# A change to a kernel

A Trainium2 kernel in raw Bass. Each change is traced through the code before it is run; then its result is given, and at the end why.

## The inputs

The reference program's inputs, by name, type and shape:

~~~text
L0_attn_x: float32 [4, 512, 128]
L0_attn_wq: float32 [128, 128]
L0_attn_wk: float32 [128, 128]
L0_attn_wv: float32 [128, 128]
L0_attn_wgq: float32 [128, 64]
L0_attn_wgk: float32 [128, 64]
L0_attn_wgv: float32 [128, 64]
L0_attn_r_out_w: float32 [64, 128]
L0_attn_gate_local_w: float32 [16, 8]
L0_attn_gate_remote_w: float32 [16, 8]
L0_attn_w_out: float32 [128, 128]
L0_ffn_w_gate: float32 [352, 128]
L0_ffn_w_up: float32 [352, 128]
L0_ffn_w_down: float32 [128, 352]
L1_attn_w_q: float32 [128, 1024]
L1_attn_w_k: float32 [128, 1024]
L1_attn_w_v: float32 [128, 1024]
L1_attn_w_u: float32 [1024, 128]
L1_attn_b_u: float32 [128]
L1_ffn_w1_w: float32 [512, 128]
L1_ffn_w1_s: float32 [512]
L1_ffn_w2_w: float32 [512, 128]
L1_ffn_w2_s: float32 [512]
L1_ffn_h1_w: float32 [512, 512]
L1_ffn_h1_s: float32 [512]
L1_ffn_h2_w: float32 [512, 512]
L1_ffn_h2_s: float32 [512]
L1_ffn_w3_w: float32 [128, 512]
L1_ffn_w3_s: float32 [128]
L2_attn_Wqkv: float32 [128, 384]
L2_attn_Wproj: float32 [128, 128]
L2_attn_lambda_q1: float32 [64]
L2_attn_lambda_k1: float32 [64]
L2_attn_lambda_q2: float32 [64]
L2_attn_lambda_k2: float32 [64]
L2_ffn_Wqkv: float32 [6, 128, 3072]
L2_ffn_q_scale: float32 [6, 64]
L2_ffn_k_scale: float32 [6, 64]
L2_ffn_Wo: float32 [6, 1024, 128]
L2_ffn_ln_g: float32 [6, 128]
L2_ffn_ln_b: float32 [6, 128]
L2_ffn_W1: float32 [6, 128, 682]
L2_ffn_b1: float32 [6, 682]
L2_ffn_W2: float32 [6, 341, 128]
L2_ffn_b2: float32 [6, 128]
L3_attn_A: float32 [128, 16, 16]
L3_attn_Bp: float32 [128, 16]
L3_attn_Cp: float32 [128, 16]
L3_attn_Dp: float32 [128]
L3_attn_Wg: float32 [128, 128]
L3_attn_bg: float32 [128]
L3_attn_gamma: float32 [128]
L3_attn_beta: float32 [128]
L3_ffn_wqkv: float32 [2, 128, 1536]
L3_ffn_q_scale: float32 [2, 64]
L3_ffn_k_scale: float32 [2, 64]
L3_ffn_wo: float32 [2, 512, 128]
L3_ffn_ln_g: float32 [2, 128]
L3_ffn_ln_b: float32 [2, 128]
L3_ffn_w1: float32 [2, 128, 682]
L3_ffn_b1: float32 [2, 682]
L3_ffn_w2: float32 [2, 341, 128]
L3_ffn_b2: float32 [2, 128]
~~~

## The kernel

This version passes the check below. Parts that the changes do not touch are left out, as marked.

~~~python
from contextlib import ExitStack
import numpy as np
import concourse.bass as bass
from concourse import mybir
ALU = mybir.AluOpType
ACT = mybir.ActivationFunctionType
F32 = mybir.dt.float32
BF16 = mybir.dt.bfloat16
U32 = mybir.dt.uint32
X = mybir.AxisListType.X
P = 128
BATCH, SEQ, DIM = 4, 512, 128
TILES = BATCH * SEQ // P
TPB = SEQ // P
LN_EPS = 1e-5
# ... lines 16 to 18 left out
        self.sem = stage.sem(name)
        self.per = per
    def at(self, it, k=1):
        return it * self.per + k
# ... lines 23 to 33 left out
        for sem in sems:
            self.nc.sync.sem_clear(sem)
        self.nc.all_engine_barrier()
    def sb(self, name, shape, dt=F32):
        return self.ctx.enter_context(self.nc.sbuf_tensor(f"{self.name}_{name}", shape, dt))
    def bank(self, name, shape=(P, 512), dt=F32):
        return self.ctx.enter_context(self.nc.psum_tensor(f"{self.name}_{name}", list(shape), dt))
    def sem(self, name):
        sem = self.ctx.enter_context(self.nc.semaphore(f"{self.name}_{name}"))
        self.sems.append(sem)
        return sem
    def event(self, name, per=1):
        e = Event(self, name, per)
        self.events.append(e)
        return e
    def restart(self):
        self.clear([e.sem for e in self.events])
def spread(ap, axis, n):
    a = ap.unsqueeze(axis)
    shape = list(a.shape)
    shape[axis] = n
    return a.to_broadcast(shape)
def load_inputs(nc, g, dram):
    with Stage(nc, "load") as st:
        loaded = st.sem("loaded")
# ... lines 59 to 61 left out
            def _(pool):
                pool.memset(g["half"][:, :], -0.5).then_inc(halved, 1)
            @block.sync
            def _(sp):
                sp.dma_start(g["x"][:, :, :], dram["L0_attn_x"].rearrange("b (t p) c -> p (b t) c", p=P)).then_inc(loaded, 16)
                sp.dma_start(g["ident"][:, :], dram["c_ident"]).then_inc(loaded, 16)
                sp.dma_start(g["identb"][:, :], dram["c_identb"]).then_inc(loaded, 16)
                sp.wait_ge(loaded, 3 * 16)
def layer_norm(nc, g, name):
    x, xn, xnT, ident = g["x"], g["xn"], g["xnT"], g["ident"]
    with Stage(nc, name) as st:
        stats = st.sb("stats", [P, TPB, 6])
        mv = st.sb("mv", [P, TPB, 2])
        vare = st.sb("vare", [P, TPB])
        rstd = st.sb("rstd", [P, TPB])
        staged = st.sb("staged", [P, TPB, P])
        turned = st.bank("turned")
        stepped = st.event("stepped", 5)
        rooted = st.event("rooted", 1)
# ... lines 81 to 98 left out
                def _(pool):
                    for t in range(TPB):
                        pool.wait_ge(stepped.sem, stepped.at(t, 3))
                        pool.tensor_tensor(rstd[:, t:t + 1], vare[:, t:t + 1], g["half"][:, 0:1], ALU.pow).then_inc(rooted.sem, 1)
                @block.tensor
                def _(pe):
                    for t in range(TPB):
                        pe.wait_ge(stepped.sem, stepped.at(t, 5))
                        pe.transpose(turned[:, t * P:(t + 1) * P], staged[:, t, :], ident[:, :]).then_inc(turned_up.sem, 1)
                @block.scalar
                def _(act):
                    act.wait_ge(turned_up.sem, TPB)
                    act.activation(xnT[:, bass.ds(b * SEQ, SEQ)], turned[:, :], ACT.Copy)
# ... lines 112 to 119 left out
            def _(act):
                act.activation(u[:, :, :], u[:, :, :], ACT.Silu).then_inc(gated, 1)
            @block.vector
            def _(v):
                v.wait_ge(gated, 1)
                v.tensor_tensor(s[:, :, :], s[:, :, :], u[:, :, :], ALU.mult).then_inc(product, 1)
                v.wait_ge(product, 1)
                v.tensor_tensor(x[:, :, :], x[:, :, :], s[:, :, :], ALU.add)
# ... lines 128 to 132 left out
            def _(sp):
                sp.dma_start(out.rearrange("b (t p) c -> p (b t) c", p=P), g["x"][:, :, :]).then_inc(stored, 16)
                sp.wait_ge(stored, 16)
def transformer(nc, g, dram, name, depth, heads, window, hid, wqkv, qs, ks, wo, ln_g, ln_b, w1, b1, w2, b2):
    HD = 64
    INNER = heads * HD
    NG = heads // 8
# ... lines 140 to 147 left out
    NT = depth * TILES
    ND = 3 if window < HD else 2
    xnT, u, ident, identb = g["xnT"], g["u"], g["ident"], g["identb"]
# ... lines 151 to 154 left out
        part = lambda s, k: (s - k) // NG - 1 if (s - k) % NG == 0 and 0 <= (s - k) // NG - 1 < NT else None
# ... lines 156 to 159 left out
    for now, turn, ahead, tail, ffn, last in slots():
        for kind, n in (("q", ahead), ("k", ahead), ("v", ahead)):
            if n is not None:
                wa_job[kind, n] = len(wa_job)
        for kind, n in (("p0", now), ("p1", now), ("gate", ffn), ("up", ffn), ("q", turn), ("k", turn), ("o", now)):
# ... lines 165 to 184 left out
        plain = st.sb("plain", [P, TILES, P])
# ... lines 186 to 202 left out
        stats = st.sb("stats", [P, 6])
        mv = st.sb("mv", [P, 2])
        vare = st.sb("vare", [P, 1])
        rstd = st.sb("rstd", [P, 1])
        ln = st.sb("ln", [P, 2, DIM])
# ... lines 208 to 212 left out
        T = st.bank("T", [P, 2, 512])
        S = st.bank("S", [P, 2, 512])
# ... lines 215 to 241 left out
        y_up = st.event("y_up")
# ... lines 243 to 245 left out
        rooted = st.event("rooted")
# ... lines 247 to 314 left out
                            pool.tensor_tensor(inv[:, n % 2, r, :], ssq[:, n % 2, r, :], g["half"][:, 0:8], ALU.pow).then_inc(inved.sem, 1)
                    if tail is not None:
                        pool.wait_ge(lnd.sem, lnd.at(tail, 3))
                        pool.tensor_tensor(rstd[:, :], vare[:, :], g["half"][:, 0:1], ALU.pow).then_inc(rooted.sem, 1)
# ... lines 319 to 330 left out
                def claim(kind, n):
                    if n:
                        if kind == "v":
                            pe.wait_ge(v_in.sem, v_in.at(n - 1))
                        else:
                            pe.wait_ge(normed.sem, normed.at(n - 1, 1 if kind == "q" else 2))
                    return wa[:, wa_job[kind, n] % 3, :]
# ... lines 338 to 481 left out
                def square(kind, n):
                    r = 0 if kind == "q" else 1
                    act.wait_ge(wa_up.sem, wa_up.at(wa_job[kind, n]))
                    if n:
                        act.wait_ge(summed.sem, summed.at(n - 1, r + 1))
                    act.activation(sq[:, r].rearrange("p h d -> p (h d)"), wa[:, wa_job[kind, n] % 3, :], ACT.Square).then_inc(squared.sem, 1)
# ... lines 488 to 619 left out
            def _(act):
                act.activation(plain[0:64, :, :].rearrange("p t k -> p (t k)").rearrange("p (b s) -> p b s", b=BATCH), resid[0:64, :, 0:SEQ], ACT.Copy).then_inc(plained, 1)
                for k in range(BATCH):
                    act.wait_ge(back_up, k + 1)
                    act.activation(u[:, TPB * k:TPB * k + TPB, :].rearrange("p t c -> p (t c)"), (wa[:, 0], wa[:, 1], T[:, 0], T[:, 1])[k], ACT.Copy)
            @block.vector
            def _(v):
                v.tensor_copy(plain[64:P, :, :].rearrange("p t k -> p (t k)").rearrange("p (b s) -> p b s", b=BATCH), resid[64:P, :, 1:SEQ + 1]).then_inc(plained, 1)
            @block.tensor
            def _(pe):
                pe.wait_ge(plained, 2)
                for k in range(BATCH):
                    bank = (wa[:, 0], wa[:, 1], T[:, 0], T[:, 1])[k]
                    for i in range(TPB):
                        m = pe.transpose(bank[:, i * P:(i + 1) * P], plain[:, TPB * k + i, :], ident[:, :])
                    m.then_inc(back_up, 1)
def attention0(nc, g, d):
    H, HD, LH, WIN, LAT = 16, 8, 8, 32, 64
    G, LG = H // 4, LH // 4
    CHUNK = SEQ // LAT
    BLK = 64
    SPAN = WIN + BLK
# ... lines 642 to 646 left out
    s, ident, xnT = g["s"], g["ident"], g["xnT"]
    with Stage(nc, "a0") as st:
# ... lines 649 to 687 left out
        A = st.bank("A", [P, 2, 512])
        B = st.bank("B", [P, 2, 512])
        EF = st.bank("EF", [P, 2, 512])
        T = st.bank("T", [P, 2, 512])
        banks = [r[:, i, :] for r in (A, B, EF, T) for i in range(2)]
        loaded = st.sem("loaded")
# ... lines 694 to 760 left out
            def _(act):
                act.wait_ge(logit_up, 1)
                act.activation(gates[:, :, :, :].rearrange("p t a h -> p (t a h)"), banks[0], ACT.Sigmoid)
                act.wait_ge(lat_up, 1)
                act.wait_ge(zeroed, 7)
                act.activation(gk[:, :, :].rearrange("p c n -> p (c n)"), banks[1], ACT.Identity, bias=kone[:, 0:1], scale=1.0 / CHUNK)
# ... lines 767 to 776 left out
        for half in range(HALVES):
# ... lines 778 to 1144 left out
def ffn0(nc, g, d):
    HID, BL = 352, 16
    HC = [(c, min(P, HID - c)) for c in range(0, HID, P)]
    u, ident, xn = g["u"], g["ident"], g["xn"]
    MAXN = TPB * HID
    with Stage(nc, "f0") as st:
# ... lines 1151 to 1154 left out
        src = st.sb("src", [P, MAXN])
# ... lines 1156 to 1159 left out
        scale = st.sb("scale", [P, MAXN // BL])
# ... lines 1161 to 1164 left out
        bank = [st.bank(f"bank{i}") for i in range(8)]
        loaded = st.sem("loaded")
        zeroed = st.sem("zeroed")
        STEPS = 14
        def round_fp4(v, stepped, base, signed, sign_at, n):
# ... lines 1170 to 1173 left out
            def step(m):
                nonlocal k
                k += 1
                m.then_inc(stepped.sem, 1)
                v.wait_ge(stepped.sem, k)
# ... lines 1179 to 1192 left out
        stepped = st.event("stepped")
        staged = st.event("staged")
        signed = st.event("signed")
        turned = st.event("turned")
# ... lines 1197 to 1200 left out
            def _(pool):
                pool.memset(wgu[:, :, :, :], 0.0).then_inc(zeroed, 1)
# ... lines 1203 to 1212 left out
            def _(v):
                v.wait_ge(loaded, 5 * 16)
                v.wait_ge(zeroed, 1)
                v.tensor_copy(src[:, 0:NW], wgu[:, :, :, :].rearrange("p a c n -> p (a c n)")).then_inc(staged.sem, 1)
                v.tensor_copy(src[:, NW:NW + HID], wd[:, :]).then_inc(staged.sem, 1)
                v.wait_ge(staged.sem, 2)
                round_fp4(v, stepped, 0, signed, 2, NW + HID)
# ... lines 1220 to 1249 left out
        y_up = st.event("y_up")
# ... lines 1251 to 1309 left out
def attention1(nc, g, d):
    H, HD = 16, 64
    PAIRS = H // 2
# ... lines 1313 to 1317 left out
    s, ident, xnT = g["s"], g["ident"], g["xnT"]
    with Stage(nc, "a1") as st:
# ... lines 1320 to 1335 left out
        R = st.sb("R", [P, 2, SEQ])
        oT = st.sb("oT", [P, 2, SEQ])
        A = st.bank("A", [P, 4, 512])
        T = st.bank("T", [P, 2, 512])
        O = st.bank("O")
        Y = st.bank("Y")
        loaded = st.sem("loaded")
        order, jobs, job_of = [], [], {}
# ... lines 1344 to 1364 left out
        for job in order:
# ... lines 1366 to 1383 left out
        y_up = st.event("y_up")
        y_in = st.event("y_in")
        with nc.Block() as block:
# ... lines 1387 to 1397 left out
            def _(pe):
                def claim(job):
# ... lines 1400 to 1410 left out
                def project(kind, n):
                    bank = claim((kind, n, 0))
                    if kind == "v":
                        half, t = divmod(n % PAIRS, TPB)
# ... lines 1415 to 1463 left out
                def out(n):
# ... lines 1465 to 1468 left out
                    for t in range(TPB):
                        m = pe.matmul(Y[:, t * P:(t + 1) * P], oT[:, n % 2, t * P:(t + 1) * P], wu[:, c, :], start=(c == 0 and t == 0), stop=(c == PAIRS - 1),
                                      skip_group_check=True)
# ... lines 1472 to 1488 left out
            def _(act):
                def exps(n, t):
# ... lines 1491 to 1494 left out
                    for h in range(2):
                        act.activation(p[:, n % 2, h, AT[t]:AT[t] + (t + 1) * P], A[:, 2 * (t % 2) + h, 0:(t + 1) * P], ACT.Exp,
                                       bias=nmax[:, n % 2, t, h:h + 1], accum_out=den[:, n % 2, t, h:h + 1]).then_inc(exped.sem, 1)
                def turned(n, i):
# ... lines 1499 to 1505 left out
                for n in range(-4, UNITS + 4):
# ... lines 1507 to 1529 left out
                    if 0 <= n + 4 < UNITS:
                        b, i = divmod(n + 4, PAIRS)
                        half, t = divmod(i, TPB)
# ... lines 1533 to 1538 left out
            def _(pool):
                for n in range(UNITS):
                    pool.wait_ge(recip.sem, n + 1)
                    if n >= 2:
                        pool.wait_ge(T_up.sem, job_of["R", n - 2, 0] + 1)
                    pool.tensor_copy(rep[:, n % 2, :, :, :].rearrange("p t h e -> p (t h) e"),
                                     spread(rden[:, n % 2, :, :].rearrange("p t h -> p (t h)"), 2, HD)).then_inc(spread_in.sem, 1)
            @block.vector
            def _(v):
# ... lines 1548 to 1552 left out
                def turned(n, i):
# ... lines 1554 to 1592 left out
def ffn1(nc, g, d):
    HID, C = 512, 4
    u, xnT = g["u"], g["xnT"]
    with Stage(nc, "f1") as st:
# ... lines 1597 to 1607 left out
        bank = [st.bank(f"bank{i}") for i in range(8)]
        loaded = st.sem("loaded")
# ... lines 1610 to 1617 left out
        y_up = st.event("y_up", TPB)
# ... lines 1619 to 1634 left out
                def _(pool):
                    pool.tensor_copy(xb[:, :], xnT[:, bass.ds(b * SEQ, SEQ)]).then_inc(xb_in.sem, 1)
# ... lines 1637 to 1676 left out
def attention2(nc, g, d):
# ... lines 1678 to 1688 left out
    s, ident, identb, xnT, att = g["s"], g["ident"], g["identb"], g["xnT"], g["u"]
    with Stage(nc, "a2") as st:
# ... lines 1691 to 1714 left out
        A = st.bank("A", [P, 4, 512])
        B = st.bank("B", [P, 4, 512])
        banks = [A[:, i, :] for i in range(4)] + [B[:, i, :] for i in range(4)]
        loaded = st.sem("loaded")
# ... lines 1719 to 1768 left out
            def _(act):
                for n in range(KR):
                    act.wait_ge(v_proj, n + 1)
                    act.activation(vT.rearrange("p (t r) -> p t r", r=KR)[:, :, n], banks[n], ACT.Copy).then_inc(vg_in, 1)
                act.wait_ge(lamd, 2)
                act.activation(lexp[:, :], lsum[:, :], ACT.Exp).then_inc(lamx, 1)
# ... lines 1775 to 1790 left out
        for half in range(HALVES):
# ... lines 1792 to 1796 left out
            with nc.Block() as block:
# ... lines 1798 to 1820 left out
                def _(act):
                    for n in range(0, NF, 2):
                        act.wait_ge(filled.sem, n + 1)
                        dst, src = place(n)
# ... lines 1825 to 1828 left out
                        else:
                            act.activation(dst, src, ACT.Identity, bias=kone[:, 0:1]).then_inc(even_in.sem, 1)
                @block.vector
                def _(v):
                    for n in range(1, NF, 2):
                        v.wait_ge(filled.sem, n + 1)
                        dst, src = place(n)
# ... lines 1836 to 1839 left out
                        else:
                            v.tensor_scalar(dst, src, kone[:, 0:1], None, ALU.add).then_inc(odd_in.sem, 1)
            jobs, job_of = [], {}
# ... lines 1843 to 1865 left out
            shifted = st.event("shifted" + hn)
# ... lines 1867 to 1872 left out
            with nc.Block() as block:
                @block.tensor
                def _(pe):
                    def claim(kind, u, c):
                        k = job_of[kind, u, c]
                        if k >= 4:
# ... lines 1879 to 1881 left out
                            elif was == "maxima":
                                pe.wait_ge(shifted.sem, shifted.at(m))
# ... lines 1884 to 1902 left out
                    def chunk(u, c):
                        k, j = part_of(c)
                        pe.wait_ge(shifted.sem, shifted.at(u))
# ... lines 1906 to 1946 left out
                def _(act):
                    for u in range(UNITS + 1):
                        for c in range(12):
                            if u < UNITS:
# ... lines 1951 to 1953 left out
                                if c == 0 and u >= 2:
                                    act.wait_ge(B_up.sem, job_of["weigh", u - 2, 0] + 1)
                                at = sum(WIDTH[:k])
                                act.activation(pt[:, u % 2, j, at:at + WIDTH[k]], B[:, b % 4, 0:WIDTH[k]], ACT.Exp).then_inc(exped.sem, 1)
                            if c == 7 and u:
# ... lines 1959 to 1962 left out
                                act.activation(oS[:, (u - 1) % 2, :], B[:, b % 4, :], ACT.Copy).then_inc(o_in.sem, 1)
                @block.gpsimd
                def _(pool):
                    nothing = pool.to_reg(0.0)
                    for u in range(UNITS):
                        for kt, at in ((0, START[0]), (1, START[1]), (3, START[3]), (2, START[2])):
                            pool.wait_ge(exped.sem, exped.at(u, {0: 4, 1: 8, 3: 8, 2: 12}[kt]))
                            tile = pt[:, u % 2, :, at:at + P]
                            pool.affine_select(out=tile, in_=tile, pattern=[[0, GH], [1, P]], compare_op=ALU.is_ge, fill=nothing, base=0, channel_multiplier=-1).then_inc(selected.sem, 1)
                @block.vector
                def _(v):
                    def maxima(u, h):
                        t, pair = tile_of(h)
                        v.wait_ge(scored.sem, scored.at(u, h + 1))
                        v.tensor_reduce(nmax[:, u % 2, t, :].rearrange("p (j e) -> p j e", e=32)[:, 2 * pair:2 * pair + 2, 0],
                                        A[:, 2 * pair:2 * pair + 2, 0:(t + 1) * P], X, ALU.max, negate=True).then_inc(maxed.sem, 1)
                    def shift(u):
                        b = job_of["maxima", u, 0]
                        v.wait_ge(B_up.sem, b + 1)
                        row = Q[:, u].rearrange("p t r -> p (t r)")
                        v.tensor_tensor(row, B[:, b % 4, :], row, ALU.add).then_inc(shifted.sem, 1)
                    def finish(u):
# ... lines 1985 to 1990 left out
                        v.tensor_tensor(on[:, u % 2].rearrange("p j t e -> p t j e"), out[:, :, :, 0:HD], spread(rden[:, u % 2], 3, HD),
                                        ALU.mult).then_inc(normed.sem, 1)
                        v.wait_ge(normed.sem, normed.at(u))
                        for pair in range(2):
                            at = (2 * kv + pair) * HD
                            v.scalar_tensor_tensor(out=att[:, (b0 + bl) * TPB:(b0 + bl + 1) * TPB, at:at + HD], in0=on[:, u % 2, 2 * pair + 1],
                                                   scalar=nlam[:, 0:1], in1=on[:, u % 2, 2 * pair], op0=ALU.mult, op1=ALU.add).then_inc(attended.sem, 1)
                    for u in range(-2, UNITS + 1):
                        for h in range(8):
                            if u + 2 < UNITS:
                                maxima(u + 2, h)
                            if h == 3 and 0 <= u + 1 < UNITS:
                                shift(u + 1)
# ... lines 2004 to 2012 left out
        with nc.Block() as block:
            @block.tensor
            def _(pe):
                for b in range(BATCH):
                    for t in range(TPB):
                        m = pe.transpose(banks[b][:, t * P:(t + 1) * P], att[:, b * TPB + t, :], ident[:, :])
# ... lines 2019 to 2027 left out
                for b in range(BATCH):
                    pe.wait_ge(y2_in.sem, b + 1)
                    for t in range(TPB):
                        m = pe.transpose(banks[4 + b][:, t * P:(t + 1) * P], y2T[:, b, t * P:(t + 1) * P], ident[:, :])
                    m.then_inc(y3_up.sem, 1)
            @block.scalar
            def _(act):
                for b in range(BATCH):
                    act.wait_ge(at_up.sem, b + 1)
                    act.activation(attT[:, b, :], banks[b], ACT.Copy, scale=1.0 - LAMBDA_INIT).then_inc(at_in.sem, 1)
                for b in range(BATCH):
                    act.wait_ge(y2_up.sem, b + 1)
                    act.activation(y2T[:, b, :].rearrange("p (m t) -> p t m", t=TPB), banks[b].rearrange("p (t m) -> p t m", t=TPB),
                                   ACT.Copy).then_inc(y2_in.sem, 1)
            @block.vector
            def _(v):
                for b in range(BATCH):
                    v.wait_ge(y1_up.sem, b + 1)
                    v.tensor_copy(y1[:, b, :, :].rearrange("p t m -> p (t m)"), banks[4 + b]).then_inc(y1_in.sem, 1)
                for b in range(BATCH):
# ... lines 2048 to 2056 stand in the diff
        Bp = st.sb("Bp", [P, N])
        Cp = st.sb("Cp", [P, N])
        Dp = st.sb("Dp", [P, 1])
        wg = st.sb("wg", [P, P])
        bg = st.sb("bg", [P, 1])
# ... lines 2062 to 2091 stand in the diff
                sp.dma_start(A[:, :, :], d["L3_attn_A"]).then_inc(loaded, 16)
                sp.dma_start(Bp[:, :], d["L3_attn_Bp"]).then_inc(loaded, 16)
                sp.dma_start(Cp[:, :], d["L3_attn_Cp"]).then_inc(loaded, 16)
                sp.dma_start(Dp[:, :], d["L3_attn_Dp"].rearrange("(p a) -> p a", a=1)).then_inc(loaded, 16)
                sp.dma_start(wg[:, :], d["t_L3_attn_Wg"]).then_inc(loaded, 16)
# ... lines 2097 to 2246 stand in the diff
    return np.stack([np.where(ok, 0.0, MASKED), np.where(ok & (j >= window), 0.0, MASKED)], 1).astype(np.dtype("bfloat16"))
def program(nc, dram, out):
    with ExitStack() as ctx:
        def keep(name, shape, dt=F32):
            return ctx.enter_context(nc.sbuf_tensor(name, shape, dt))
        g = {
            "x": keep("x", [P, TILES, DIM]),
            "xn": keep("xn", [P, TILES, DIM]),
            "xnT": keep("xnT", [P, TILES * P]),
            "s": keep("s", [P, TILES, DIM]),
            "u": keep("u", [P, TILES, DIM]),
            "half": keep("half", [P, 32]),
            "ident": keep("ident", [P, P]),
            "identb": keep("identb", [P, P], BF16),
        }
        load_inputs(nc, g, dram)
        for layer in range(4):
            layer_norm(nc, g, f"norm{layer}")
            ATTENTION[layer](nc, g, dram)
            FFN[layer](nc, g, dram)
            combine(nc, g, f"combine{layer}")
        store_output(nc, g, out)
def copy_xn(nc, g, name):
    with Stage(nc, name) as st:
        with nc.Block() as block:
            @block.vector
            def _(v):
                v.tensor_copy(g["u"][:, :, :], g["xn"][:, :, :])
# ... lines 2275 to 2282 left out
def rotary_table(window):
    half = np.arange(0, 64, 2, dtype=np.float32)
    inv_freq = (1.0 / np.float32(10000.0) ** (half / 64)).astype(np.float32)
# ... lines 2286 to 2288 left out
    base = ((half + np.float32(0.4 * 64)) / np.float32(1.4 * 64)).astype(np.float32)
    power = (t - SEQ // 2) / np.float32(window // 2)
    scale = (base[None, :] ** power[:, None]).astype(np.float32)
    scale = np.concatenate([scale, scale], -1)
    cos, sin = np.cos(freqs), np.sin(freqs)
    sin = np.concatenate([-sin[:, :32], sin[:, 32:]], -1)
    tab = np.stack([cos * scale * 8, sin * scale * 8, cos / scale, sin / scale])
# ... lines 2296 to 2366 left out
~~~

## The check

Each version is built for the chip and then run in the instruction-level simulator with its race detector on. The run must end, and the outputs must be finite and agree with the reference within bounds. A version can fail by a data race, a semaphore race, a deadlock, NaN or inf, wrong values, a read of memory that it has not written, or a refusal by the build. The simulator fills memory that was never written with NaN and refuses most reads of bytes that still belong to an earlier tile.

## Change 1, to the kernel above

~~~diff
--- before.py
+++ after.py
@@ -2048,9 +2048,12 @@
                     v.wait_ge(y3_up.sem, b + 1)
                     v.tensor_copy(s[:, b * TPB:(b + 1) * TPB, :].rearrange("p t m -> p (t m)"), banks[4 + b])
 def attention3(nc, g, d):
-    N, T = 16, 16
+    N, T, E = 16, 16, 8
+    G = DIM // E
     CH = SEQ // T
     R = BATCH * CH
+    LEVELS = 5
+    SQUARES = 4 + LEVELS - 1
     s, ident, xnT = g["s"], g["ident"], g["xnT"]
     with Stage(nc, "a3") as st:
         A = st.sb("A", [P, N, N])
@@ -2062,30 +2065,80 @@
         gam = st.sb("gam", [P, DIM])
         bet = st.sb("bet", [P, DIM])
         gate = st.sb("gate", [P, TILES * P])
-        xg = st.sb("xg", [P, TILES * P])
+        xg = st.sb("xg", [P, T, R])
         V = st.sb("V", [P, T, N])
-        W = st.sb("W", [P, T + 1, N])
+        W = st.sb("W", [P, N, T + 1])
         h = st.sb("h", [P, T])
-        h0 = st.sb("h0", [P, 1])
-        pw = st.sb("pw", [P, 2, N, N])
-        prod = st.sb("prod", [P, N, N, N])
+        toep = st.sb("toep", [P, T, T])
         tmp = st.sb("tmp", [P, N, N])
-        y = st.sb("y", [P, R, T])
-        U = st.sb("U", [P, N, R])
-        S = st.sb("S", [P, CH + 1, BATCH, N])
-        rec = st.sb("rec", [P, BATCH, N])
-        stats = st.sb("stats", [P, TPB, 6])
-        mv = st.sb("mv", [P, TPB, 2])
-        vare = st.sb("vare", [P, TPB])
-        rstd = st.sb("rstd", [P, TPB])
-        ln = st.sb("ln", [P, TPB, DIM])
-        bank = [st.bank(f"bank{i}") for i in range(8)]
+        power = st.sb("power", [P, 3 + LEVELS - 1, G, P])
+        turned = st.sb("turned", [P, 2, G, P])
+        mV = st.sb("mV", [P, G, P])
+        mW = st.sb("mW", [P, G, P])
+        mT = st.sb("mT", [P, G, P])
+        X0 = st.sb("X0", [P, G, R])
+        Z = st.sb("Z", [P, G, CH + 1, BATCH])
+        stats = st.sb("stats", [P, T, 6])
+        mv = st.sb("mv", [P, T, 2])
+        vare = st.sb("vare", [P, T])
+        rstd = st.sb("rstd", [P, T])
+        back = st.sb("back", [P, T])
+        ln = gate[:, :].rearrange("p (i c) -> p i c", c=DIM)
+        ring = st.bank("ring", [P, 4, 512])
+        Y = st.bank("Y", [P, 4, 512])
+        dx = nc.dram_tensor("a3_dx", (DIM, T, R), F32).ap()
+        dm = nc.dram_tensor("a3_dm", (3, DIM, T, N), F32).ap()
+        ds = nc.dram_tensor("a3_ds", (BATCH * SEQ, DIM), F32).ap()
+        slot = lambda p: p % 2 if p < 4 else p - 2
         loaded = st.sem("loaded")
-        gated_up = st.event("gated_up")
-        sig_in = st.event("sig_in")
-        xg_in = st.event("xg_in")
-        did = st.event("did")
-        powd = st.event("powd")
+        cleared = st.sem("cleared")
+        blocks = st.sem("blocks")
+        gated_up = st.sem("gated_up")
+        sig_in = st.sem("sig_in")
+        xg_in = st.sem("xg_in")
+        xg_out = st.sem("xg_out")
+        xg_back = st.sem("xg_back")
+        did = st.sem("did")
+        V_done = st.sem("V_done")
+        W_done = st.sem("W_done")
+        h_done = st.sem("h_done")
+        toep_done = st.sem("toep_done")
+        V_out = st.sem("V_out")
+        W_out = st.sem("W_out")
+        toep_out = st.sem("toep_out")
+        V_back = st.sem("V_back")
+        W_back = st.sem("W_back")
+        toep_back = st.sem("toep_back")
+        up = st.event("up")
+        p_in = st.event("p_in", 4)
+        t_in = st.event("t_in", 4)
+        z_in = st.event("z_in", 4)
+        y_up = st.sem("y_up")
+        counted = st.event("counted", T)
+        merged = st.event("merged", T)
+        safe = st.event("safe")
+        rooted = st.event("rooted")
+        shifted = st.event("shifted")
+        applied = st.event("applied", 4)
+        scaled = st.event("scaled")
+        finished = st.event("finished")
+        ln_out = st.sem("ln_out")
+        s_back = st.sem("s_back")
+        jobs = [("turned", 0, q) for q in range(4)]
+        for p in range(1, 5):
+            for q in range(4):
+                jobs += [("power", p, q), ("turned", p, q)]
+        jobs += [("state", 0, q) for q in range(4)]
+        for k in range(LEVELS):
+            for q in range(4):
+                jobs.append(("state", k + 1, q))
+                if 5 + k <= SQUARES:
+                    jobs.append(("power", 5 + k, q))
+                    if 5 + k < SQUARES:
+                        jobs.append(("turned", 5 + k, q))
+        job_of = {job: m for m, job in enumerate(jobs)}
+        done = {"power": p_in, "turned": t_in, "state": z_in}
+        count = lambda kind, p, q: (done[kind].sem, done[kind].at(p - (kind == "power"), q + 1))
         with nc.Block() as block:
             @block.sync
             def _(sp):
@@ -2097,150 +2150,212 @@
                 sp.dma_start(bg[:, :], d["L3_attn_bg"].rearrange("(p a) -> p a", a=1)).then_inc(loaded, 16)
                 sp.dma_start(gam[:, :], d["L3_attn_gamma"].rearrange("(a n) -> a n", a=1).to_broadcast([P, DIM])).then_inc(loaded, 16)
                 sp.dma_start(bet[:, :], d["L3_attn_beta"].rearrange("(a n) -> a n", a=1).to_broadcast([P, DIM])).then_inc(loaded, 16)
-                sp.wait_ge(loaded, 8 * 16)
+                def diagonal(dst, src, landed):
+                    for e in range(E):
+                        sp.dma_start(dst[16 * e:16 * e + 16, :, 16 * e:16 * e + 16], src.rearrange("(g e) a b -> e a g b", e=E)[e]).then_inc(landed, 16)
+                sp.wait_ge(cleared, 1)
+                diagonal(power[:, 0], d["L3_attn_A"], blocks)
+                sp.wait_ge(xg_in, BATCH)
+                sp.dma_start(dx, xg[:, :, :]).then_inc(xg_out, 16)
+                sp.wait_ge(xg_out, 16)
+                sp.dma_start(X0[:, :, :], dx.rearrange("(g e) j r -> (e j) g r", e=E)).then_inc(xg_back, 16)
+                sp.wait_ge(V_done, 1)
+                sp.dma_start(dm[0], V[:, :, :]).then_inc(V_out, 16)
+                sp.wait_ge(V_out, 16)
+                sp.wait_ge(cleared, 2)
+                diagonal(mV, dm[0], V_back)
+                sp.wait_ge(W_done, 1)
+                sp.dma_start(dm[1], W[:, :, 1:T + 1]).then_inc(W_out, 16)
+                sp.wait_ge(toep_done, T)
+                sp.dma_start(dm[2], toep[:, :, :]).then_inc(toep_out, 16)
+                sp.wait_ge(W_out, 16)
+                sp.wait_ge(cleared, 4)
+                diagonal(mW, dm[1], W_back)
+                sp.wait_ge(toep_out, 16)
+                diagonal(mT, dm[2], toep_back)
+                for k in range(4):
+                    sp.wait_ge(finished.sem, k + 1)
+                    for b in range(BATCH):
+                        sp.dma_start(ds.rearrange("(b c i) m -> b c i m", b=BATCH, i=T)[b, :, 4 * k:4 * k + 4, :],
+                                     ln[:, 4 * k:4 * k + 4, :].rearrange("(c b) i m -> b c i m", b=BATCH)[b]).then_inc(ln_out, 16)
+                sp.wait_ge(ln_out, 4 * BATCH * 16)
+                sp.dma_start(s[:, :, :], ds.rearrange("(n p) m -> p n m", p=P)).then_inc(s_back, 16)
+                sp.wait_ge(s_back, 16)
             @block.tensor
             def _(pe):
+                def claim(job):
+                    m = job_of[job]
+                    if m >= 4:
+                        pe.wait_ge(*count(*jobs[m - 4]))
+                    return ring[:, m % 4, :].rearrange("p (g c) -> p g c", g=4)
+                def square(kind, p, q):
+                    if p > 1:
+                        pe.wait_ge(*count("power", p - 1, q))
+                    pe.wait_ge(*count("turned", p - 1, q))
+                    bank = claim((kind, p, q))
+                    plain, other = power[:, slot(p - 1)], turned[:, (p - 1) % 2]
+                    for i in range(4):
+                        at = 4 * q + i
+                        if kind == "power":
+                            m = pe.matmul(bank[:, i, :], other[:, at, :], plain[:, at, :], start=True, stop=True, skip_group_check=True)
+                        else:
+                            m = pe.matmul(bank[:, i, :], plain[:, at, :], other[:, at, :], start=True, stop=True, skip_group_check=True)
+                    m.then_inc(up.sem, 1)
+                def state(k, q):
+                    bank = claim(("state", k, q))
+                    if k == 0:
+                        pe.wait_ge(xg_back, 16)
+                        pe.wait_ge(V_back, E * 16)
+                    else:
+                        pe.wait_ge(*count("power", 3 + k, q))
+                        pe.wait_ge(*count("state", k - 1, q))
+                    for i in range(4):
+                        at = 4 * q + i
+                        if k == 0:
+                            m = pe.matmul(bank[:, i, :], mV[:, at, :], X0[:, at, :], start=True, stop=True, skip_group_check=True)
+                        else:
+                            far = 2 ** (k - 1)
+                            m = pe.matmul(bank[:, i, 0:BATCH * (CH - far)], power[:, slot(3 + k), at, :],
+                                          Z[:, at, 1:CH + 1 - far, :].rearrange("p c b -> p (c b)"), start=True, stop=True, skip_group_check=True)
+                    m.then_inc(up.sem, 1)
                 pe.wait_ge(loaded, 8 * 16)
                 for b in range(BATCH):
-                    pe.matmul(bank[b][:, :], wg[:, :], xnT[:, b * SEQ:(b + 1) * SEQ], start=True, stop=True).then_inc(gated_up.sem, 1)
+                    pe.matmul(Y[:, b, :], wg[:, :], xnT[:, b * SEQ:(b + 1) * SEQ], start=True, stop=True).then_inc(gated_up, 1)
+                pe.wait_ge(blocks, E * 16)
+                for kind, p, q in jobs:
+                    if kind == "state":
+                        state(p, q)
+                    elif p == 0:
+                        bank = claim((kind, p, q))
+                        for i in range(4):
+                            m = pe.transpose(bank[:, i, :], power[:, 0, 4 * q + i, :], ident[:, :])
+                        m.then_inc(up.sem, 1)
+                    else:
+                        square(kind, p, q)
+                    if (kind, p) == ("state", 1) and q == 3:
+                        pe.wait_ge(toep_back, E * 16)
+                        pe.wait_ge(sig_in, BATCH)
+                        for at in range(G):
+                            pe.matmul(Y[:, at // 4, (at % 4) * P:(at % 4 + 1) * P], X0[:, at, :], mT[:, at, :], start=(at % 4 == 0), stop=False,
+                                      skip_group_check=True)
+                pe.wait_ge(W_back, E * 16)
+                for q in range(4):
+                    pe.wait_ge(*count("state", LEVELS, q))
+                    for i in range(4):
+                        at = 4 * q + i
+                        m = pe.matmul(Y[:, q, i * P:(i + 1) * P], Z[:, at, 0:CH, :].rearrange("p c b -> p (c b)"), mW[:, at, :], start=False, stop=True,
+                                      skip_group_check=True)
+                    m.then_inc(y_up, 1)
             @block.scalar
             def _(act):
                 for b in range(BATCH):
-                    act.wait_ge(gated_up.sem, b + 1)
-                    act.activation(gate[:, b * SEQ:(b + 1) * SEQ], bank[b][:, :], ACT.Sigmoid, bias=bg[:, :]).then_inc(sig_in.sem, 1)
+                    act.wait_ge(gated_up, b + 1)
+                    act.activation(gate[:, b * SEQ:(b + 1) * SEQ], Y[:, b, :], ACT.Sigmoid, bias=bg[:, :]).then_inc(sig_in, 1)
+                for m, (kind, p, q) in enumerate(jobs):
+                    if kind == "power":
+                        act.wait_ge(up.sem, m + 1)
+                        act.activation(power[:, slot(p), 4 * q:4 * q + 4, :].rearrange("p g c -> p (g c)"), ring[:, m % 4, :], ACT.Copy).then_inc(p_in.sem, 1)
+                    elif kind == "turned":
+                        act.wait_ge(up.sem, m + 1)
+                        act.activation(turned[:, p % 2, 4 * q:4 * q + 4, :].rearrange("p g c -> p (g c)"), ring[:, m % 4, :], ACT.Copy).then_inc(t_in.sem, 1)
+                act.wait_ge(y_up, 4)
+                y = Y[:, :, :].rearrange("p q x -> p (q x)").rearrange("p (c i) -> p i c", i=T)
+                act.wait_ge(xg_in, BATCH)
+                for k in range(4):
+                    act.wait_ge(shifted.sem, k + 1)
+                    for i in range(4 * k, 4 * k + 4):
+                        act.activation(ln[:, i, :], y[:, i, :], ACT.Identity, bias=back[:, i:i + 1], scale=rstd[:, i:i + 1]).then_inc(applied.sem, 1)
             @block.gpsimd
             def _(pool):
-                pool.wait_ge(loaded, 8 * 16)
+                pool.memset(power[:, 0], 0.0).then_inc(cleared, 1)
+                pool.memset(mV[:, :, :], 0.0).then_inc(cleared, 1)
+                pool.memset(mW[:, :, :], 0.0).then_inc(cleared, 1)
+                pool.memset(mT[:, :, :], 0.0).then_inc(cleared, 1)
+                pool.memset(Z[:, :, 0, :], 0.0).then_inc(cleared, 1)
+                pool.memset(toep[:, :, :], 0.0).then_inc(cleared, 1)
                 for b in range(BATCH):
-                    pool.wait_ge(sig_in.sem, b + 1)
-                    if b:
-                        pool.wait_ge(xg_in.sem, b)
-                    pool.tensor_tensor(xg[:, b * SEQ:(b + 1) * SEQ], xnT[:, b * SEQ:(b + 1) * SEQ], gate[:, b * SEQ:(b + 1) * SEQ],
-                                       ALU.mult).then_inc(xg_in.sem, 1)
+                    pool.wait_ge(sig_in, b + 1)
+                    seq = slice(b * SEQ, (b + 1) * SEQ)
+                    dst = xg[:, :, :].rearrange("p j (c b) -> p b c j", b=BATCH)[:, b]
+                    pool.tensor_tensor(dst, xnT[:, seq].rearrange("p (c j) -> p c j", j=T), gate[:, seq].rearrange("p (c j) -> p c j", j=T),
+                                       ALU.mult).then_inc(xg_in, 1)
+                pool.wait_ge(h_done, 1)
+                pool.wait_ge(cleared, 6)
+                for j in range(T):
+                    pool.tensor_copy(toep[:, j, j:T], h[:, 0:T - j]).then_inc(toep_done, 1)
+                for k in range(4):
+                    pool.wait_ge(safe.sem, k + 1)
+                    pool.tensor_tensor(rstd[:, 4 * k:4 * k + 4], vare[:, 4 * k:4 * k + 4], g["half"][:, 0:4], ALU.pow).then_inc(rooted.sem, 1)
+                    if k:
+                        pool.wait_ge(scaled.sem, k)
+                        tile = ln[:, 4 * k - 4:4 * k, :]
+                        pool.tensor_tensor(tile, tile, spread(bet[:, :], 1, 4), ALU.add).then_inc(finished.sem, 1)
+                pool.wait_ge(scaled.sem, 4)
+                tile = ln[:, 12:16, :]
+                pool.tensor_tensor(tile, tile, spread(bet[:, :], 1, 4), ALU.add).then_inc(finished.sem, 1)
             @block.vector
             def _(v):
                 n = 0
                 def step(m):
                     nonlocal n
                     n += 1
-                    m.then_inc(did.sem, 1)
-                    v.wait_ge(did.sem, n)
+                    m.then_inc(did, 1)
+                    v.wait_ge(did, n)
                 v.wait_ge(loaded, 8 * 16)
                 At = A[:, :, :].rearrange("p n m -> p m n")
-                step(v.tensor_copy(V[:, 0, :], Bp[:, :]))
-                step(v.tensor_copy(W[:, 0, :], Cp[:, :]))
+                step(v.tensor_copy(V[:, T - 1, :], Bp[:, :]))
+                for k in range(1, T):
+                    step(v.tensor_tensor(tmp[:, :, :], At, spread(V[:, T - k, :], 1, N), ALU.mult))
+                    step(v.tensor_reduce(V[:, T - 1 - k, :], tmp[:, :, :], X, ALU.add))
+                v.sem_inc(V_done, 1)
+                step(v.tensor_copy(W[:, :, 0], Cp[:, :]))
                 for k in range(1, T + 1):
-                    if k < T:
-                        step(v.tensor_tensor(tmp[:, :, :], At, spread(V[:, k - 1, :], 1, N), ALU.mult))
-                        step(v.tensor_reduce(V[:, k, :], tmp[:, :, :], X, ALU.add))
-                    step(v.tensor_tensor(tmp[:, :, :], A[:, :, :], spread(W[:, k - 1, :], 1, N), ALU.mult))
-                    step(v.tensor_reduce(W[:, k, :], tmp[:, :, :], X, ALU.add))
-                step(v.tensor_tensor(tmp[:, :, :], V[:, :, :], spread(Cp[:, :], 1, T), ALU.mult))
+                    step(v.tensor_tensor(tmp[:, :, :], A[:, :, :], spread(W[:, :, k - 1], 1, N), ALU.mult))
+                    step(v.tensor_reduce(W[:, :, k], tmp[:, :, :], X, ALU.add))
+                v.sem_inc(W_done, 1)
+                step(v.tensor_tensor(tmp[:, :, :], W[:, :, 0:T].rearrange("p n k -> p k n"), spread(Bp[:, :], 1, T), ALU.mult))
                 step(v.tensor_reduce(h[:, :], tmp[:, :, :], X, ALU.add))
-                src = A
-                for k in range(4):
-                    a = A[:, :, :] if k == 0 else pw[:, (k - 1) % 2]
-                    step(v.tensor_tensor(prod[:, :, :, :], spread(a, 2, N), spread(a.rearrange("p n m -> p m n"), 1, N), ALU.mult))
-                    step(v.tensor_reduce(pw[:, k % 2], prod[:, :, :, :], X, ALU.add))
-                step(v.tensor_scalar(h0[:, :], h[:, 0:1], Dp[:, 0:1], 1.0, ALU.add, ALU.add))
-                v.wait_ge(xg_in.sem, BATCH)
-                x = xg[:, :].rearrange("p (r t) -> p r t", t=T)
-                step(v.tensor_scalar(y[:, :, :], x, h0[:, 0:1], None, ALU.mult))
-                for k in range(1, T):
-                    step(v.scalar_tensor_tensor(out=y[:, :, k:T], in0=x[:, :, 0:T - k], scalar=h[:, k:k + 1], in1=y[:, :, k:T],
-                                                op0=ALU.mult, op1=ALU.add))
-                step(v.memset(S[:, 0, :, :], 0.0))
-        st.restart()
-        added = st.event("added")
-        with nc.Fori(0, N // 2) as m:
-            with nc.Block() as block:
-                @block.vector
-                def _(v):
-                    x = xg[:, :].rearrange("p (r t) -> p r t", t=T)
-                    for j in range(T):
-                        if j:
-                            v.wait_ge(added.sem, j)
-                        for k in range(2):
-                            out = U[:, bass.ds(2 * m + k, 1), :].rearrange("p a r -> p (a r)")
-                            vk = V[:, T - 1 - j, bass.ds(2 * m + k, 1)]
-                            if j == 0:
-                                i = v.tensor_scalar(out, x[:, :, j], vk, None, ALU.mult)
-                            else:
-                                i = v.scalar_tensor_tensor(out=out, in0=x[:, :, j], scalar=vk, in1=out, op0=ALU.mult, op1=ALU.add)
-                        i.then_inc(added.sem, 1)
-            st.restart()
-        multiplied = st.event("multiplied", 3)
-        UNROLL = 4
-        with nc.Fori(0, CH // UNROLL) as c:
-            with nc.Block() as block:
-                @block.vector
-                def _(v):
-                    last = pw[:, 1]
-                    Uc = U[:, :, :].rearrange("p n (b c) -> p c b n", b=BATCH)
-                    for k in range(UNROLL):
-                        if k:
-                            v.wait_ge(multiplied.sem, 3 * k)
-                        now = S[:, bass.ds(UNROLL * c + k, 1), :, :].rearrange("p a b n -> p (a b) n")
-                        nxt = S[:, bass.ds(UNROLL * c + k + 1, 1), :, :].rearrange("p a b n -> p (a b) n")
-                        v.tensor_tensor(prod[:, 0:BATCH, :, :], spread(now, 2, N), spread(last.rearrange("p n m -> p m n"), 1, BATCH),
-                                        ALU.mult).then_inc(multiplied.sem, 1)
-                        v.wait_ge(multiplied.sem, 3 * k + 1)
-                        v.tensor_reduce(rec[:, :, :], prod[:, 0:BATCH, :, :], X, ALU.add).then_inc(multiplied.sem, 1)
-                        v.wait_ge(multiplied.sem, 3 * k + 2)
-                        v.tensor_tensor(nxt, rec[:, :, :], Uc[:, bass.ds(UNROLL * c + k, 1), :, :].rearrange("p a b n -> p (a b) n"), ALU.add).then_inc(multiplied.sem, 1)
-            st.restart()
-        with nc.Fori(0, T // 2) as i:
-            with nc.Block() as block:
-                @block.vector
-                def _(v):
-                    yv = y[:, :, :].rearrange("p (b c) t -> p b c t", b=BATCH)
-                    Sv = S[:, 0:CH, :, :].rearrange("p c b n -> p b c n")
-                    for n in range(N):
-                        if n:
-                            v.wait_ge(added.sem, n)
-                        for k in range(2):
-                            out = yv[:, :, :, bass.ds(2 * i + k, 1)].rearrange("p b c a -> p b (c a)")
-                            m = v.scalar_tensor_tensor(out=out, in0=Sv[:, :, :, n], scalar=W[:, bass.ds(2 * i + k + 1, 1), n],
-                                                       in1=out, op0=ALU.mult, op1=ALU.add)
-                        m.then_inc(added.sem, 1)
-            st.restart()
-        yT_up = st.event("yT_up")
-        stepped = st.event("stepped")
-        rooted = st.event("rooted")
-        with nc.Fori(0, BATCH) as b:
-            with nc.Block() as block:
-                @block.gpsimd
-                def _(pool):
-                    pool.tensor_copy(gate[:, 0:SEQ], y[:, bass.ds(b * CH, CH), :].rearrange("p r t -> p (r t)")).then_inc(powd.sem, 1)
-                    pool.wait_ge(stepped.sem, 3)
-                    pool.tensor_tensor(rstd[:, :], vare[:, :], g["half"][:, 0:TPB], ALU.pow).then_inc(rooted.sem, 1)
-                @block.tensor
-                def _(pe):
-                    pe.wait_ge(powd.sem, 1)
-                    for t in range(TPB):
-                        m = pe.transpose(bank[0][:, t * P:(t + 1) * P], gate[:, t * P:(t + 1) * P], ident[:, :])
-                    m.then_inc(yT_up.sem, 1)
-                @block.vector
-                def _(v):
-                    v.wait_ge(yT_up.sem, 1)
-                    for t in range(TPB):
-                        m = v.bn_stats(stats[:, t, :], bank[0][:, t * P:(t + 1) * P])
-                    m.then_inc(stepped.sem, 1)
-                    v.wait_ge(stepped.sem, 1)
-                    for t in range(TPB):
-                        m = v.bn_aggr(mv[:, t, :], stats[:, t, :])
-                    m.then_inc(stepped.sem, 1)
-                    v.wait_ge(stepped.sem, 2)
-                    v.tensor_scalar(vare[:, :], mv[:, :, 1], LN_EPS, None, ALU.add).then_inc(stepped.sem, 1)
-                    v.wait_ge(rooted.sem, 1)
-                    for t in range(TPB):
-                        m = v.tensor_scalar(ln[:, t, :], bank[0][:, t * P:(t + 1) * P], mv[:, t, 0:1], rstd[:, t:t + 1], ALU.subtract, ALU.mult)
-                    m.then_inc(stepped.sem, 1)
-                    v.wait_ge(stepped.sem, 4)
-                    v.tensor_tensor(ln[:, :, :], ln[:, :, :], spread(gam[:, :], 1, TPB), ALU.mult).then_inc(stepped.sem, 1)
-                    v.wait_ge(stepped.sem, 5)
-                    v.tensor_tensor(s[:, bass.ds(b * TPB, TPB), :], ln[:, :, :], spread(bet[:, :], 1, TPB), ALU.add).then_inc(stepped.sem, 1)
-            st.restart()
+                step(v.tensor_scalar(h[:, 0:1], h[:, 0:1], Dp[:, 0:1], 1.0, ALU.add, ALU.add))
+                v.sem_inc(h_done, 1)
+                v.wait_ge(cleared, 5)
+                for k in range(LEVELS + 1):
+                    for q in range(4):
+                        m = job_of["state", k, q]
+                        v.wait_ge(up.sem, m + 1)
+                        bank = ring[:, m % 4, :].rearrange("p (g c) -> p g c", g=4)
+                        four = slice(4 * q, 4 * q + 4)
+                        if k == 0:
+                            v.tensor_copy(Z[:, four, 1:CH + 1, :].rearrange("p g c b -> p g (c b)"), bank).then_inc(z_in.sem, 1)
+                        else:
+                            far = 2 ** (k - 1)
+                            v.wait_ge(*count("state", k - 1, q))
+                            part = Z[:, four, 1 + far:CH + 1, :].rearrange("p g c b -> p g (c b)")
+                            v.tensor_tensor(part, bank[:, :, 0:BATCH * (CH - far)], part, ALU.add).then_inc(z_in.sem, 1)
+                v.wait_ge(y_up, 4)
+                y = Y[:, :, :].rearrange("p q x -> p (q x)").rearrange("p (c i) -> p i c", i=T)
+                def measure(k):
+                    for i in range(4 * k, 4 * k + 4):
+                        v.bn_stats(stats[:, i, :], y[:, i, :]).then_inc(counted.sem, 1)
+                    for i in range(4 * k, 4 * k + 4):
+                        v.wait_ge(counted.sem, i + 1)
+                        v.bn_aggr(mv[:, i, :], stats[:, i, :]).then_inc(merged.sem, 1)
+                    v.wait_ge(merged.sem, 4 * k + 4)
+                    v.tensor_scalar(vare[:, 4 * k:4 * k + 4], mv[:, 4 * k:4 * k + 4, 1], LN_EPS, None, ALU.add).then_inc(safe.sem, 1)
+                def shift(k):
+                    cols = slice(4 * k, 4 * k + 4)
+                    v.wait_ge(rooted.sem, k + 1)
+                    v.scalar_tensor_tensor(out=back[:, cols], in0=mv[:, cols, 0], scalar=-1.0, in1=rstd[:, cols], op0=ALU.mult, op1=ALU.mult).then_inc(shifted.sem, 1)
+                def scale(k):
+                    v.wait_ge(applied.sem, applied.at(k, 4))
+                    tile = ln[:, 4 * k:4 * k + 4, :]
+                    v.tensor_tensor(tile, tile, spread(gam[:, :], 1, 4), ALU.mult).then_inc(scaled.sem, 1)
+                for k in range(6):
+                    if k < 4:
+                        measure(k)
+                    if 1 <= k < 5:
+                        shift(k - 1)
+                    if k >= 2:
+                        scale(k - 2)
 def block_masks(window):
     q, j = np.arange(P)[:, None] % 64, np.arange(window + 64)[None, :]
     ok = (j >= q) & (j <= q + window)
~~~

### Trace

1. Inventory, in diff order.
 - Constants: E=8, G=16, LEVELS=5, SQUARES=8.
 - Buffers: `xg` becomes [P,T,R] and `W` becomes [P,N,T+1]. New are `toep`, `power` (7 slots), `turned` (2), `mV/mW/mT`, `X0`, `Z`, `back`. `ln` is a view of `gate`. PSUM is `ring` (4 banks) and `Y` (4 banks). DRAM scratch is `dx, dm, ds`.
 - Semaphores and the `jobs` list.
 - sync: diagonal loads, bounces through DRAM, the final store and reload into `s`.
 - tensor: gate matmuls, squarings, state scan, output into `Y`.
 - scalar: sigmoid, ring evacuation, normalisation.
 - gpsimd: memsets, `xg`, `toep`, pow, beta.
 - vector: V, W, h, state adds, statistics. The four `Fori` loops go.

2. Space. `power` is 7·16·128·4 = 57344 bytes, `turned` 16384, the three m-buffers 24576, `X0` 8192, `Z` 8448, `xg` and `gate` 16384, the rest about 8 KB. That is near 139 KB. The globals add 41856, giving about 181 KB against roughly 208 KiB. PSUM is 4+4 banks, exactly eight. Both fit.

3. Algebra. The removed recurrence computed S'[m] = sum over n of S[n]·last[n,m]. The new `pe.matmul(bank..., power[...], Z...)` contracts partition (e n), giving sum A[n,m]Z[n], the same direction. `square` for "power" uses lhsT=`other`, the transpose, so the result is plain·plain; "turned" gives its transpose. Power 4 is A^16, one chunk. State k uses power 3+k with far = 2^(k-1): k=1 takes A^16 over 1, k=5 takes A^256 over 16. Shifts 1,2,4,8,16 cover 32 chunks.

4. Input and output matrices. `V[:, T - 1]` is Bp and slot j holds the (15-j)th product, so `mV` against `X0` gives the chunk end state. `W[:, :, 1:T + 1]` has shape [P,16,16] and lands as (e n),(e i). `toep[:, j, j:T]` takes `h[:, 0:T - j]`, so entry (j,i) is h[i-j]. `h[0]` gains Dp+1, as `h0` did. Chunk c reads `Z` index c, the state before it, and index 0 is zero. The values agree with the old formula.

5. Do slots and counts line up? `slot` gives 0,1,0,1,2,3,4,5,6 for p=0..8, inside 7. Jobs 0..3 are turned 0, 4..35 are p=1..4, 36..39 are state 0. `count("power",1,0)` is 1, `count("turned",0,0)` is 1, `count("power",8,3)` is 32, `count("state",5,3)` is 24. At job 4, `claim` waits for job 0's evacuation. At job 40, state(1,0), it waits for state(0,0), z_in≥1. The last state jobs wait for jobs four earlier, all already issued.

6. Can an evacuation overwrite a live operand? Power 2,q goes to slot 0, last read by power(1,q) and turned(1,q). ScalarE waits `up.sem, m + 1` of the later job, and the Trainium skill's TensorE page says matmuls complete in program order. Turned 6 over turned 4 follows the same pattern. For `Z`, state k is read by PE before `up`, and the vector add follows `up`; the next level waits z_in.

7. Does the start-up chain stall? sync waits cleared, then xg_in 4 (sigmoid from gate matmuls), then V_done, W_done, toep_done 16. toep_done needs h_done, which vector posts before any state wait. PE meets V_back at job 36, and toep_back after state(1,3); neither feeds sync's earlier waits. ScalarE skips state jobs. No cycle appears.

8. First writes. `power[:, 0]` is zeroed (cleared 1) before the diagonals. mV needs 2; mW and mT go after 4. `Z` column 0 is covered by vector's `cleared, 5`, which precedes every z_in that PE sees. `toep` waits for 6. At far=1 the add reads 124 columns, exactly those written. Diagonal semaphores are awaited only at their full 128, `ln_out` at 256. `X0` is reloaded after `xg_out, 16`, so each DRAM bounce is ordered, including `ds` before the read into `s`.

9. Accumulation in `Y`. PE waits `sig_in, BATCH` before reusing the gate banks. `start=(at % 4 == 0)` clears the bank's bits; at=1..3 then overwrite their own columns, and mW matmuls add. The Trainium skill's PSUM page describes exactly this for disjoint columns. `ring` starts never accumulate.

10. Output layout. Free index at·128+e·16+i is c·16+i, matching `"p (c i) -> p i c"`. Partitions are (chunk batch); `ds` row b·512+c·16+i matches the store's split. The SBUF side keeps partitions in dim 0 with step 4, 32 of them, which is a DMA operand, not a compute operand.

11. Tail waits, k=0..5. Pool at k=1 gives rooted 2, then needs scaled 1. Vector trip 2 does measure(2), shift(1), scale(0), needing rooted 2 and applied 4; both come. On trip 4, shift(3) needs rooted 4, which Pool issues after scaled 2 from trip 3. Trip 5 gives scaled 4. `back` and `rstd` reach ScalarE through `shifted`. `ln` over `gate` is guarded by ScalarE's `xg_in, BATCH`. `bet` reaches Pool through `scaled`, after vector waited for loaded.

12. Is there a bank conflict in `Y`? After shift(0), ScalarE reads `y[:, 0, :]`, stride 16 over all four banks, while vector goes on to `bn_stats` of i=8..11 over the same banks. Nothing orders these. The Trainium skill's PSUM page counts read against read on one bank as a collision on silicon. Neither changes bytes, and all PE writes precede `y_up, 4` for both, so a memory race in the ordinary sense is absent. Whether the detector counts two reads is not shown, so this stays open.

13. Weighing. Values, counts, space and chains close. The riskiest new access is the paired reading of `Y` by ScalarE and VectorE; its data is closed by `wait_ge(y_up, 4)` on both, leaving only the read-read collision. The forecast is a pass, with a bank conflict as the alternative.

Verdict before the run: it passes the check (chance of passing: 66 in 100).

### Result

The version was refused by the build.

~~~text
AssertionError: Cannot rearrange SBTensorHandle or PSumTensorHandle across different partitions
  line 2479, in kernel: program(nc, dram, out)
  line 2380, in program: ATTENTION[layer](nc, g, dram)
  line 2143, in attention3: @block.sync
  line 2180, in _: ln[:, 4 * k:4 * k + 4, :].rearrange("(c b) i m -> b c i m", b=BATCH)[b]).then_inc(ln_out, 16)
~~~

## Trying a fix

The message rejects a `rearrange` that crosses partitions of an SBUF tensor. `ln` is a view of `gate`, an SBUF tensor with 128 partitions, and the added store splits its dim 0 by `"(c b) i m -> b c i m"`. It is reached at `b` = 0 of `k` = 0, while the kernel is being traced. Step 10 took this access for a legal step of 4 partitions. Row r of `ln` is c·4+b, while `ds` is ordered b, c, i, so a repair can reorder outside the partition dimension. `ds` is scratch, so it can keep the SBUF order (c b), i, m. The reordering then falls on its DRAM side in the reload: c = 8t+n, and sequence row 128t+16n+i lands on partition 16n+i of tile 4b+t. That needs only contiguous blocks of 16 partitions of `s`. The other printed rearranges of change 1 on SBUF or PSUM keep `p` whole.

~~~diff
--- before.py
+++ after.py
@@ -2089,5 +2089,5 @@
         dx = nc.dram_tensor("a3_dx", (DIM, T, R), F32).ap()
         dm = nc.dram_tensor("a3_dm", (3, DIM, T, N), F32).ap()
-        ds = nc.dram_tensor("a3_ds", (BATCH * SEQ, DIM), F32).ap()
+        ds = nc.dram_tensor("a3_ds", (R, T, DIM), F32).ap()
         slot = lambda p: p % 2 if p < 4 else p - 2
         loaded = st.sem("loaded")
@@ -2176,10 +2176,11 @@
                 for k in range(4):
                     sp.wait_ge(finished.sem, k + 1)
-                    for b in range(BATCH):
-                        sp.dma_start(ds.rearrange("(b c i) m -> b c i m", b=BATCH, i=T)[b, :, 4 * k:4 * k + 4, :],
-                                     ln[:, 4 * k:4 * k + 4, :].rearrange("(c b) i m -> b c i m", b=BATCH)[b]).then_inc(ln_out, 16)
-                sp.wait_ge(ln_out, 4 * BATCH * 16)
-                sp.dma_start(s[:, :, :], ds.rearrange("(n p) m -> p n m", p=P)).then_inc(s_back, 16)
-                sp.wait_ge(s_back, 16)
+                    sp.dma_start(ds[:, 4 * k:4 * k + 4, :], ln[:, 4 * k:4 * k + 4, :]).then_inc(ln_out, 16)
+                sp.wait_ge(ln_out, 4 * 16)
+                for b in range(BATCH):
+                    for n in range(P // T):
+                        sp.dma_start(s[T * n:T * n + T, b * TPB:(b + 1) * TPB, :],
+                                     ds.rearrange("(t n b) i m -> b n i t m", t=TPB, b=BATCH)[b, n]).then_inc(s_back, 16)
+                sp.wait_ge(s_back, BATCH * (P // T) * 16)
             @block.tensor
             def _(pe):
~~~

No SBUF access splits its partitions now. Each store pairs shapes [128, 4, 128] and each reload [16, 4, 128]. Four stores give `ln_out` 64, and 32 reloads give `s_back` 512, both awaited in full; the reloads write disjoint blocks of `s`. The space does not change. The tensor, scalar, gpsimd and vector blocks were not reached by the build, so a refusal or race there may be hidden, with the shared reads of `Y` the main doubt. Chance of passing: 66 in 100.

The patched version failed with a data race.

~~~text
PsumBankConflict: PSUM bank conflict (core 0): Activation READ(a3_Y) and the earlier DVE READ(a3_Y) both use PSUM bank 4, partitions 0-31, and nothing orders them: the earlier instruction is DVE instruction #5776 and engine Activation is only synchronized with DVE instructions through #5772. Two engines may not access one 2048-byte PSUM bank within the same 32-partition quadrant at the same time, reads included and whether or not their bytes overlap (here partitions 0-127 on DVE and 0-127 on Activation): the bank is one single-ported RAM per partition and the hardware does not arbitrate. On trn2 the NEFF runs to completion and NRT reports TRAINIUM_NC_ERROR_TYPE_PSUM_COLLISION (NRT_EXEC_COMPLETED_WITH_ERR, code 1004), a colliding read can return corrupted data and a colliding Activation or DVE write is mostly dropped; measured for every pairing of a PE write, an Activation read or write and a DVE read or write in one block, clean across quadrants and across banks. Order the two with a semaphore wait, or put them on different banks. (neuron-cc's scheduler fences such pairs, in a pass c
~~~

### A second try, on top of the first

The first fault is gone: the build accepts the reordered stores, and a second fault that it hid now shows, the one that step 12 left open. The message sets an Activation READ of `a3_Y` against DVE instruction #5776, while Activation is synchronized with DVE only through #5772. `y[:, i, :]` steps by 16 columns, so 128 elements span all four banks of `Y`. `shifted` 1 orders ScalarE behind the first statistics, but `measure(2)` and `measure(3)` still read `Y` by `bn_stats` beside `act.activation(ln[:, i, :], ...)`. A repair must put one engine's reads wholly first. A wait for `counted` 16 alone would deadlock: `scale(0)` waits for `applied` 4 before `measure(3)` is issued. So all sixteen `bn_stats` go ahead of the k loop, and ScalarE waits for all of them.

~~~diff
--- before.py
+++ after.py
@@ -2263,4 +2263,5 @@
                 y = Y[:, :, :].rearrange("p q x -> p (q x)").rearrange("p (c i) -> p i c", i=T)
                 act.wait_ge(xg_in, BATCH)
+                act.wait_ge(counted.sem, T)
                 for k in range(4):
                     act.wait_ge(shifted.sem, k + 1)
@@ -2335,7 +2336,7 @@
                 v.wait_ge(y_up, 4)
                 y = Y[:, :, :].rearrange("p q x -> p (q x)").rearrange("p (c i) -> p i c", i=T)
+                for i in range(T):
+                    v.bn_stats(stats[:, i, :], y[:, i, :]).then_inc(counted.sem, 1)
                 def measure(k):
-                    for i in range(4 * k, 4 * k + 4):
-                        v.bn_stats(stats[:, i, :], y[:, i, :]).then_inc(counted.sem, 1)
                     for i in range(4 * k, 4 * k + 4):
                         v.wait_ge(counted.sem, i + 1)
~~~

Vector reads `Y` only in `bn_stats`, and ScalarE now starts its own reads after all 16 increments of `counted`, so no bank is shared in time. Those increments need only `y_up` 4, so the wait closes no cycle; `bn_aggr` still waits i + 1, and `rooted`, `shifted`, `applied` and `scaled` keep their counts. Space is unchanged. What remains is a late fault in the reload of `s` or the values, which no completed run has checked. Chance of passing: 82 in 100.

The patched version passed the check.

The run confirms both repairs together: the build accepts the stores and reload, and the bank conflict is gone. The version was not run on a chip. The patch cures both faults, giving up the overlap of later `bn_stats` with ScalarE's normalisation; the reload becomes 32 DMAs. "A repair must put one engine's reads wholly first" is too strong: the conflict message asks only for order or different banks.

## Why change 1 failed

The rule comes from the message: a `rearrange` of an SBUF or PSUM tensor may not cross partitions, and the added store splits dim 0 of `ln`. The builder refuses it before any instruction runs. A DRAM tensor may have its leading axis split and permuted, as `dx` has and as the reload of `ds` in the passing version has. The removed code had no such store: it transposed through `bank[0]` and wrote `s` directly.

The second fault has the rule that the Trainium skill's PSUM page gives: two engines may not access one bank in the same 32-partition quadrant at once, reads included. It is an error on trn2 as well, where a colliding read can return wrong data. `y_up` orders both engines behind the writes of the TensorEngine, but not against each other. In the removed layer norm only VectorE read the bank, so the question did not arise there.

On a chip. The build refuses this version, so no program exists and nothing reaches a chip.

The trace in hindsight. Step 10 went wrong. It reached the exact operand, noted "partitions in dim 0 with step 4, 32 of them", and closed with "which is a DMA operand, not a compute operand". It checked where the bytes would land and assumed the builder would form the view. Every other printed SBUF or PSUM `rearrange` in the change keeps `p` whole and first; only DRAM tensors such as `dx` have their leading axis split. `diagonal` reaches partition groups by slicing instead. That contrast was on the page.

Step 12 found the second fault but left it open, and step 13 carried it only as the alternative to a pass. The first try's run settled it: the detector counts two reads. The skill page that step 12 cites already made it a fault on silicon, so it should have weighed against the verdict. Step 13 was also wrong to call the data of the paired reads closed by `wait_ge(y_up, 4)`: that wait keeps both behind the writer, but a colliding read can still return wrong data. The slot counts, semaphore values and space sum in the other steps recount correctly.

To carry over. When a change stores an SBUF tile in a permuted order, check that every `rearrange` on the SBUF side keeps the partition axis whole and first, with any split of it done on the DRAM operand. Matching addresses does not show that the builder accepts the view. When two engines access one PSUM bank in the same 32-partition quadrant, reads included, check that a wait orders them against each other, not only behind the bank's writer.
